# A change to a kernel

A Trainium2 kernel in raw Bass. Each change is traced through the code before it is run; then its result is given, and at the end why.

## The inputs

The reference program's inputs, by name, type and shape:

~~~text
x: float32 [1250, 512]
src: int32 [40000]
dst: int32 [40000]
edge_attr_128: float32 [40000, 128]
edge_weight: float32 [40000]
L0_gnn_wc: float32 [512, 512]
L0_gnn_wn: float32 [512, 512]
L0_gnn_bias: float32 [512]
L1_gnn_Wq: float32 [2, 512, 512]
L1_gnn_bq: float32 [2, 512]
L1_gnn_Wk: float32 [2, 512, 512]
L1_gnn_Wv: float32 [2, 512, 512]
L1_gnn_Wo: float32 [2, 512, 512]
L1_gnn_bo: float32 [2, 512]
L1_gnn_W1: float32 [2, 256, 512]
L1_gnn_b1: float32 [2, 256]
L1_gnn_W2: float32 [2, 512, 256]
L1_gnn_b2: float32 [2, 512]
L1_gnn_g1: float32 [2, 512]
L1_gnn_beta1: float32 [2, 512]
L1_gnn_g2: float32 [2, 512]
L1_gnn_beta2: float32 [2, 512]
L1_gnn_ln_g: float32 [512]
L1_gnn_ln_b: float32 [512]
L2_gnn_W: float32 [512, 512]
L2_gnn_b: float32 [512]
L3_gnn_W_edge: float32 [128, 512]
L3_gnn_b_edge: float32 [512]
L3_gnn_eps: float32 []
L3_gnn_W1: float32 [512, 1024]
L3_gnn_b1: float32 [1024]
L3_gnn_g1: float32 [1024]
L3_gnn_be1: float32 [1024]
L3_gnn_W2: float32 [1024, 512]
L3_gnn_b2: float32 [512]
L3_gnn_g2: float32 [512]
L3_gnn_be2: float32 [512]
L3_gnn_gA: float32 [512]
L3_gnn_bA: float32 [512]
L3_gnn_M1: float32 [512, 1024]
L3_gnn_M2: float32 [1024, 512]
L3_gnn_gB: float32 [512]
L3_gnn_bB: float32 [512]
~~~

## The kernel

This version passes the check below. Parts that the changes do not touch are left out, as marked.

~~~python
import collections
import concourse.bass as bass
from concourse import mybir
F32 = mybir.dt.float32
F32R = mybir.dt.float32r
F16 = mybir.dt.float16
BF16 = mybir.dt.bfloat16
I32 = mybir.dt.int32
U32 = mybir.dt.uint32
U16 = mybir.dt.uint16
ALU = mybir.AluOpType
ACT = mybir.ActivationFunctionType
AX = mybir.AxisListType.X
P = 128
# ... lines 15 to 17 left out
NB = -(-N // P)
NP = NB * P
# ... lines 20 to 36 left out
H = 8
# ... lines 38 to 71 left out
class Norm:
# ... lines 73 to 85 left out
    def invert(self, dve, me, first=0, end=None):
        me.then(dve.reciprocal(self.dev[:, first:end], self.dev[:, first:end]))
# ... lines 88 to 100 left out
def constants(pool, k, made):
    pool.memset(k.ident[:], 0.0).then_inc(made, 1)
    pool.memset(k.before[:], 1.0).then_inc(made, 1)
    pool.memset(k.ones[:], 1.0).then_inc(made, 1)
    pool.wait_ge(made, 3)
    pool.affine_select(out=k.ident[:], in_=k.ident[:], compare_op=ALU.not_equal, fill=1.0,
                       base=0, pattern=[[-1, P]], channel_multiplier=1).then_inc(made, 1)
    pool.affine_select(out=k.before[:], in_=k.before[:], compare_op=ALU.is_gt, fill=0.0,
                       base=0, pattern=[[1, P]], channel_multiplier=-1).then_inc(made, 1)
    pool.iota(k.node_row[:], pattern=[[1, NP]], base=0, channel_multiplier=0,
              allow_small_or_imprecise_dtypes=True).then_inc(made, 1)
    pool.iota(k.row128[:], pattern=[[1, P]], base=1, channel_multiplier=0,
              allow_small_or_imprecise_dtypes=True).then_inc(made, 1)
    pool.iota(k.row128f[:], pattern=[[1, P]], base=1, channel_multiplier=0,
              allow_small_or_imprecise_dtypes=True).then_inc(made, 1)
    pool.iota(k.groups_row[:], pattern=[[1, NG3]], base=0, channel_multiplier=0,
              allow_small_or_imprecise_dtypes=True).then_inc(made, 1)
    pool.iota(k.pad_rows[:], pattern=[[0, 1]], base=0, channel_multiplier=1,
              allow_small_or_imprecise_dtypes=True).then_inc(made, 1)
    pool.iota(k.tile_of[:], pattern=[[TP, TC]], base=0, channel_multiplier=1,
              allow_small_or_imprecise_dtypes=True).then_inc(made, 1)
    pool.wait_ge(made, 11)
    pool.tensor_scalar(k.pad_rows[:], k.pad_rows[:], float(last_rows(NB - 1)), 1.0, ALU.is_ge, ALU.mult).then_inc(made, 1)
    pool.iota(k.row_of_each[:], pattern=[[1, P], [0, GT]], base=1, channel_multiplier=0,
              allow_small_or_imprecise_dtypes=True).then_inc(made, 1)
# ... lines 126 to 137 left out
def sort_edges(nc, k, a):
    S = nc.alloc_semaphore
    made, cleared, loaded = S("const_made"), S("edges_cleared"), S("edges_loaded")
# ... lines 141 to 196 left out
    with nc.Block() as block:
# ... lines 198 to 216 left out
        def _(pool):
            constants(pool, k, made)
# ... lines 219 to 227 left out
        def _(dve):
# ... lines 229 to 237 left out
            dve.wait_ge(made, TILE_OF_MADE)
# ... lines 239 to 290 left out
            def columns(i):
# ... lines 292 to 347 left out
            dve.wait_ge(made, ROWS_MADE)
# ... lines 349 to 351 left out
            with dve.Fori(0, rounds) as i:
                columns(i)
# ... lines 354 to 386 left out
        def _(pe):
# ... lines 388 to 397 left out
            def sum_terms(first, end):
                for b in range(first, end):
                    pe.wait_ge(terms_made, b + 1)
                    m = pe.matmul(ps_pos, k.ident[:], prefix[:, b, :], start=(b == 0), stop=(b == NK3 - 1))
# ... lines 402 to 406 left out
            pe.wait_ge(made, TRIANGLE_MADE)
            pe.wait_ge(x_loaded, 32)
            for b in range(NB):
# ... lines 410 to 415 left out
                for c in range(KC):
                    t = pe.transpose(ps_d[:, b % DENSE, c * P:(c + 1) * P], k.alpha[:, b, c * P:(c + 1) * P], k.ident[:])
# ... lines 418 to 458 left out
            for q, part in enumerate(MOVED):
                pe.wait_ge(merged, q + 1)
                for c in range(TC):
                    t = pe.transpose(ps_d[0:TP, q, c * P:(c + 1) * P], slots[:, c * TP:(c + 1) * TP, part], k.ident[:])
# ... lines 463 to 470 left out
        def _(act):
            act.wait_ge(loaded, 48)
            act.copy(k.rec[:, :, 0], src_i[:]).then_inc(rec_copied, 1)
            act.copy(k.rec[:, :, 2], ew_s[:]).then_inc(rec_copied, 1)
            act.copy(ew_high[:], ew_s[:]).then_inc(w_high_made, 1)
            for b in range(NB):
                act.wait_ge(x_transposed, b + 1)
                act.copy(xt[:, :, b * P:(b + 1) * P], ps_d[:, b % DENSE, :].rearrange("p (c n) -> p c n", c=KC)).then_inc(xt_copied, 1)
            act.addr_align(BLOCK, offset=0, max_nops=0)
            def save(n, row, bank):
                act.wait_ge(dense_done, n + 1)
                act.copy(row, ps_d[:, bank, :]).then_inc(beta_copied, 1)
            def stage(n, u, rows):
                act.wait_ge(dense_done, n - 1)
                act.copy(xs[:, u], xt[:, :, rows]).then_inc(x_staged, 1)
# ... lines 486 to 513 left out
            act.copy(pe_w[:], ps_p[:, 3, :]).then_inc(high_copied, 1)
# ... lines 515 to 518 left out
            for q in range(len(MOVED)):
                act.wait_ge(slots_turned, q + 1)
                act.copy(turned_slots[:, q, :, :], ps_d[0:TP, q, :].rearrange("p (c n) -> p c n", c=TC)).then_inc(slots_copied, 1)
            clear(6, ACC_BY_ACT - BY_DVE_LAST)
            for q, to in enumerate((k.src_idx, k.slot_dst, k.id_idx)):
                act.wait_ge(tiles_moved, q + 1)
                act.copy(to[:], ps_p[:, q, 0:NT])
def edge_matrices(nc, k):
    S = nc.alloc_semaphore
# ... lines 528 to 534 left out
    with nc.Block() as block:
        @block.vector
        def _(dve):
            def build(g, u):
                def of_tiles(values):
                    return values[:, bass.ds(g * GT, GT)].unsqueeze(1).to_broadcast([P, P, GT])
# ... lines 541 to 548 left out
            def add(g, u):
                to = dve.value_load(k.place3[0:1, bass.ds(g, 1)], min_val=0, max_val=(NB - 1) * NP + 2 * C3)
                dve.wait_ge(added, g * 2 + 4)
                for c, acc in enumerate((acc_c, acc_a)):
                    dve.wait_ge(chunk_done, g * 2 + c + 5)
                    rows = acc[:, bass.ds(to, C3)]
                    dve.tensor_tensor(rows, k.bank[:, 2 * u + c, 0:C3], rows, ALU.add).then_inc(added, 1)
# ... lines 556 to 594 left out
class Features:
    def __init__(self, nc, k, a):
        S = nc.alloc_semaphore
        self.k, self.a = k, a
        self.staged, self.made, self.passed = S("ids_staged"), S("parts_made"), S("features_passed")
# ... lines 600 to 604 left out
    def gather(self, pool, first, groups, turn, l=None):
# ... lines 606 to 613 left out
        gate(pool, self.staged, of(turn, 2), self.passed)
        load(first)
        for g in range(first, first + groups):
# ... lines 617 to 622 left out
            pool.tensor_copy(parts[:, 0, :], rows[:, u, :]).then_inc(self.made, 1)
            gate(pool, self.made, of(2 * g + 1, 2 * LAYER_GROUPS), self.passed)
            pool.tensor_tensor(parts[:, 1, :], rows[:, u, :], parts[:, 0, :].bitcast(F32), ALU.subtract).then_inc(self.made, 1)
            gate(pool, self.made, of(2 * g + 2, 2 * LAYER_GROUPS), self.passed)
# ... lines 627 to 633 left out
def layer0(nc, k, features):
    S = nc.alloc_semaphore
# ... lines 636 to 651 left out
    with nc.Block() as block:
# ... lines 653 to 657 left out
        def _(pe):
            for s in range(NB):
                if s >= 2:
                    pe.wait_ge(at_copied, s - 1)
                for b in range(NB):
                    t = pe.transpose(k.bank[:, 4 * (s % 2) + b // 4, b % 4 * P:(b % 4 + 1) * P], k.acc_a[:, b, s * P:(s + 1) * P], k.ident[:])
# ... lines 664 to 679 left out
            for b in range(NB):
# ... lines 681 to 683 left out
                for c in range(KC):
                    t = pe.transpose(k.bank[:, b % 4, c * P:(c + 1) * P], y[:, b, c * P:(c + 1) * P], k.ident[:])
                t.then_inc(x1t_done, 1)
        @block.scalar
        def _(act):
            for s in range(NB):
# ... lines 690 to 692 left out
                act.copy(at_rows[:, s % ROWS, 0:2 * 512].rearrange("p (b n) -> p b n", n=512), k.bank[:, 4 * (s % 2):4 * (s % 2) + 2, :])
                act.copy(at_rows[:, s % ROWS, 2 * 512:NP], k.bank[:, 4 * (s % 2) + 2, 0:NP - 2 * 512]).then_inc(at_copied, 1)
# ... lines 695 to 699 left out
            for b in range(NB):
                act.wait_ge(x1t_done, b + 1)
                act.copy(k.x1t[:, :, b * P:(b + 1) * P], k.bank[:, b % 4, :].rearrange("p (c n) -> p c n", c=KC)).then_inc(x1t_copied, 1)
        @block.vector
        def _(dve):
# ... lines 705 to 747 left out
            norm.invert(dve, me)
# ... lines 749 to 769 left out
def turned(pe, k, bank, rows, j, n):
    for o in range(n):
        t = pe.transpose(k.bank[:, bank, o * P:(o + 1) * P], rows[:, o, j * P:(j + 1) * P], k.ident[:])
# ... lines 773 to 775 left out
def project(nc, k, a, l, at):
    S = at.sem
# ... lines 778 to 797 left out
    with nc.Block() as block:
# ... lines 799 to 818 left out
        def _(pe):
            def turn(j):
                pe.wait_ge(w_loaded[j], 16)
                for c in range(KC):
                    n = j * KC + c
                    if n >= 2:
                        pe.wait_ge(w_low, n - 1)
                    turned(pe, k, n % 2, rows[j], c, KC).then_inc(w_turned, 1)
            turn(0)
            turn(1)
            pe.wait_ge(v_loaded, 16 * 8)
            pe.transpose(k.bank[:, 7, 0:at.NV], at.vec_rows[0:at.NV, :], k.ident[0:at.NV, 0:at.NV]).then_inc(v_turned, 1)
# ... lines 831 to 842 left out
            turn(2)
# ... lines 844 to 851 left out
        def _(act):
            def high_part(j, c):
                act.wait_ge(w_turned, j * KC + c + 1)
                act.copy(w_in[j][:, 0, c, :], k.bank[:, (j * KC + c) % 2, :]).then_inc(w_high, 1)
            for i in range(KC):
                act.copy(x_high[:, i, :], k.x1t[:, i, :]).then_inc(x_high_made, 1)
                high_part(0, i)
            for c in range(KC):
                high_part(1, c)
# ... lines 861 to 864 left out
                    act.wait_ge(split, n // 3 - 1)
                at0, wide = EVEN[n % 3]
                act.activation(whole[:, n // 3 % 2, at0:at0 + wide], k.bank[:, 2 + n % 4, 0:wide], ACT.Identity,
                               bias=at.bq[:, n // 3:n // 3 + 1], scale=DH ** -0.5).then_inc(q_copied, 1)
            for n in range(12):
                act.wait_ge(k_done, n + 1)
                if n % 3 == 0:
                    act.wait_ge(split, n // 3 + 3)
                at0, wide = EVEN[n % 3]
                act.copy(whole[:, n // 3 % 2, at0:at0 + wide], k.bank[:, 2 + n % 4, 0:wide]).then_inc(k_copied, 1)
            for c in range(KC):
                high_part(2, c)
            act.wait_ge(split, 2 * HP)
            for b in range(NB):
                act.wait_ge(val_done, b + 1)
                for u in range(2):
                    act.copy(at.val_high(u)[:, :, b, :], k.bank[:, 2 + b % 4, :].rearrange("p (h u d) -> p h u d", u=2, d=DH)[:, :, u, :]).then_inc(v_high_made, 1)
        @block.vector
        def _(dve):
            me = Steps(nc, dve, at.sem("project_dve"))
            def low_part(j, c):
                n = j * KC + c
                dve.wait_ge(w_high, n + 1)
                dve.tensor_tensor(w_in[j][:, 1, c, :], k.bank[:, n % 2, :], w_in[j][:, 0, c, :].bitcast(F32), ALU.subtract).then_inc(w_low, 1)
            me.then(dve.memset(whole[:, :, W3E:NP], 0.0))
            for i in range(KC):
                dve.wait_ge(x_high_made, i + 1)
                dve.tensor_tensor(x_low[:, i, :], k.x1t[:, i, :], x_high[:, i, :].bitcast(F32), ALU.subtract).then_inc(x_low_made, 1)
                low_part(0, i)
            for c in range(KC):
                low_part(1, c)
            dve.wait_ge(v_turned, 1)
            dve.tensor_copy(at.vec[:], k.bank[:, 7, 0:at.NV]).then_inc(v_ready, 1)
            dve.wait_ge(v_ready, 1)
            dve.tensor_scalar(at.bq[:], at.vec[:, 0:KC], DH ** -0.5, None, ALU.mult).then_inc(bq_scaled, 1)
            for n in range(2 * HP):
                dve.wait_ge(q_copied if n < HP else k_copied, 3 * (n % HP) + 3)
                if n >= 2:
                    dve.wait_ge(saved, 32 * (n - 1))
                me.then(dve.tensor_copy(high[:, n % 2, :], whole[:, n % 2, :]))
                dve.tensor_tensor(low[:, n % 2, :], whole[:, n % 2, :], high[:, n % 2, :].bitcast(F32), ALU.subtract).then_inc(split, 1)
            for c in range(KC):
                low_part(2, c)
            for b in range(NB):
                dve.wait_ge(v_high_made, 2 * b + 2)
                for u in range(2):
                    dve.tensor_tensor(at.val_low(u)[:, :, b, :], k.bank[:, 2 + b % 4, :].rearrange("p (h u d) -> p h u d", u=2, d=DH)[:, :, u, :],
                                      at.val_high(u)[:, :, b, :].bitcast(F32), ALU.subtract).then_inc(v_low_made, 1)
BLOCKS = H * NB
THIRD = EVEN[0][1]
SCORES = 3 * THIRD
HALF = NB // 2
def score_plan():
    plan = []
    for n in range(BLOCKS):
        p = (n - (2 * NB + 5)) // (2 * NB)
        if n >= 2 * NB + 5 and (n - (2 * NB + 5)) % (2 * NB) == 0:
            plan.append(("spread", p))
        plan.append(("scores", n))
    plan.append(("spread", HP - 1))
    return plan
def attend(nc, k, a, l, at, features):
    S = at.sem
    loaded, keys, queries, queries_low = at.loaded, at.keys, at.queries, at.queries_low
    scored, taken, exp_done = S("scored"), S("scores_taken"), S("exp_done")
    pads_zeroed, turned, high_made, low_made = S("p_pads_zeroed"), S("p_turned"), S("p_high_made"), S("p_low_made")
    half_done, rest_copied, batch_added = S("pv_half_done"), S("pv_rest_copied"), S("pv_batch_added")
    inv_ready, pair_done = S("inv_ready"), S("pair_done")
    r = Region(nc, at.tiles_end, at.low_tiles_start)
    AHEAD = 3
    p = r.take("p", [P, AHEAD, NP], F32)
    p_high = r.take("pt_high", [P, 3, HALF, 2 * P], F32R)
    p_low = Region(nc, at.low_tiles_end, k.tail - 4 * KC * NP).take("pt_low", [P, 3, HALF, 2 * P], F32R)
    rest = r.take("pv_rest", [P, 2 * P], F32)
    bound = r.take("bound", [P, 4], F32)
    sums, inv = r.take("sums", [P, 2, NB, 2], F32), r.take("inv_s", [P, 2, NB, 2], F32)
    features.places(r, "1", ATTEND_GROUPS)
    flat = k.bank[:].rearrange("p b n -> p (b n)")
    plan = score_plan()
    place = {item: i for i, item in enumerate(plan)}
# ... lines 945 to 952 stand in the diff
        return v0, DH - v0, at.agg[v0:v0 + DH, h // 2, at0:at0 + 2 * P], slice(m % 2 * 2 * P, (m % 2 + 1) * 2 * P)
    at.wo_rows_at(at.val_start + 4 * NB * P * (H - 3))
    spread_all = Region(nc, at.val_start + 4 * NB * P, at.temps).take("inv_spread", [P, HP, NB, P], F32)
    def spread_inv(pair):
        return spread_all[:, pair, :, :]
    with nc.Block() as block:
        @block.gpsimd
        def _(pool):
            features.gather(pool, FIRST_GROUPS, ATTEND_GROUPS, 2, l)
        @block.sync
        def _(sp):
            for h in range(1, H):
                if h >= 2:
                    sp.wait_ge(scored, place["scores", (h - 1) * NB - 1] + 1)
                at.load_tiles(sp, h)
            sp.wait_ge(half_done, 2 * HALF * (H - 1))
            at.load_wo(sp, 0)
        @block.tensor
        def _(pe):
            def scores(n):
                h, b = n // NB, n % NB
                u = h % 2
                if b == 0:
                    for j in range(6):
                        pe.wait_ge(loaded[u][j], 16 * (h // 2 + 1))
                i = place["scores", n]
                if i:
                    pe.wait_ge(taken, i)
                for c in range(3):
                    at0 = c * THIRD
                    to = k.bank[:, c, 0:THIRD]
                    pe.matmul(to, queries[:, u, b * P:(b + 1) * P], keys[:, u, at0:at0 + THIRD], start=True, stop=False)
                    m = pe.matmul(to, queries_low[:, u, b * P:(b + 1) * P], keys[:, u, at0:at0 + THIRD], start=False, stop=True)
                m.then_inc(scored, 1)
            def spread(pair):
# ... lines 988 to 1002 stand in the diff
                pe.wait_ge(low_made, 2 * (2 * m + 1) + u + 1)
                if u == 0 and m:
                    pe.wait_ge(batch_added, m)
                to = k.bank[:, 3, m % 2 * 2 * P:(m % 2 + 1) * 2 * P]
                for j in range(HALF):
                    v, slot = at.val[:, h, u * HALF + j, :], (2 * m + u) % 3
                    pe.matmul(to, v, p_high[:, slot, j, :], start=(u == 0 and j == 0), stop=False)
                    x = pe.matmul(to, v, p_low[:, slot, j, :], start=False, stop=(u == 1 and j == HALF - 1))
                x.then_inc(half_done, 1)
            following = iter(plan)
# ... lines 1013 to 1028 stand in the diff
        def _(act):
            def exp(n):
                act.wait_ge(taken, place["scores", n] + 1)
                if n == 0:
                    act.wait_ge(pads_zeroed, 1)
                rows = p[:, n % AHEAD, 0:SCORES]
                act.activation(rows, rows, ACT.Exp, bias=bound[:, n % 4:n % 4 + 1], scale=-1.0,
                               accum_out=sums[:, n // (2 * NB) % 2, n % NB, n // NB % 2:n // NB % 2 + 1]).then_inc(exp_done, 1)
            def high_part(n, u):
                act.wait_ge(turned, 2 * n + u + 1)
# ... lines 1039 to 1045 stand in the diff
                    act.wait_ge(batch_added, m)
                v0, s0, _, columns = batch_rows(m)
                act.copy(rest[v0:v0 + DH, :], k.bank[s0:s0 + DH, 3, columns]).then_inc(rest_copied, 1)
# ... lines 1049 to 1058 stand in the diff
        @block.vector
        def _(dve):
            me = Steps(nc, dve, at.sem("attend_dve"))
            def take(n):
                i = place["scores", n]
                dve.wait_ge(scored, i + 1)
                if n >= AHEAD:
                    dve.wait_ge(turned, 2 * (n - AHEAD) + 2)
                dve.tensor_tensor_reduce(out=thirds(p[:, n % AHEAD, :]), in0=k.bank[:, 0:3, 0:THIRD], in1=thirds(k.log_counts[:, n % NB, :]),
                                         scale=-1.0, scalar=-NEVER / 2, op0=ALU.add, op1=ALU.min, accum_out=bound[:, n % 4:n % 4 + 1]).then_inc(taken, 1)
# ... lines 1069 to 1075 stand in the diff
                v0, _, rows, columns = batch_rows(m)
                dve.tensor_tensor(rows, k.bank[v0:v0 + DH, 3, columns], rest[v0:v0 + DH, :], ALU.add).then_inc(batch_added, 1)
            def invert(pair):
                dve.wait_ge(exp_done, 2 * NB * (pair + 1))
                me.then(dve.tensor_scalar(inv[:, pair % 2], sums[:, pair % 2], 1e-16, None, ALU.add))
                me.then(dve.reciprocal(inv[:, pair % 2], inv[:, pair % 2]))
                dve.tensor_copy(spread_inv(pair).rearrange("p b (u d) -> p b u d", u=2), inv[:, pair % 2].unsqueeze(3).to_broadcast([P, NB, 2, DH])).then_inc(inv_ready, 1)
            def divide(pair):
                dve.wait_ge(batch_added, 2 * HALF * (pair + 1))
                i = place["spread", pair]
                dve.wait_ge(scored, i + 1)
                rows = at.agg[:, pair, :]
                dve.tensor_tensor(rows, rows, flat[:, 0:NP], ALU.mult).then_inc(taken, 1)
            dve.memset(p[:, :, SCORES:NP], 0.0).then_inc(pads_zeroed, 1)
            following = iter(plan)
# ... lines 1091 to 1108 stand in the diff
    S = at.sem
    w_loaded, rows, w_turned, w_copied = at.wo_loaded, at.wo_rows, S("wo12_turned"), S("wo12_copied")
    o_done, o_added, f_done, f_added, h_done, h_copied = S("o_done"), S("o_added"), S("f_done"), S("f_added"), S("h_done"), S("h_copied")
    var_ready, dev_ready, x_ready = S("bn_var_ready"), S("bn_dev_ready"), S("bn_x_ready")
    r = Region(nc, at.wo_rows_end, at.wq_at)
    wo = r.take("wo_in", [P, KC, D], F32)
    w1 = r.take("w1_in", [P, KC, FF], F32)
    w2 = r.take("w2_in", [P, FF // P, D], F32)
    norm = Norm(nc, r, "bn", KC)
    scale, shift = r.take("bn_scale", [P, KC], F32), r.take("bn_shift", [P, KC], F32)
    hid = r.take("hidden", [P, FF // P, NP], F32)
    FP = FF // P
    OTHERS = 4
    features.places(r, "2", LAYER_GROUPS - ATTEND_GROUPS)
    turns = [(0, c, KC, wo[:, c, :]) for c in range(KC)] + [(1, c, FP, w1[:, c, :]) for c in range(KC)] + [(2, c, KC, w2[:, c, :]) for c in range(FP)]
    with nc.Block() as block:
        @block.gpsimd
        def _(pool):
            features.gather(pool, FIRST_GROUPS + ATTEND_GROUPS, LAYER_GROUPS - ATTEND_GROUPS, 3, l)
        @block.sync
        def _(sp):
            for j in (1, 2):
                at.load_wo(sp, j)
            if following:
                following.load_w(sp, following.wq_rows, 0)
        @block.tensor
        def _(pe):
            def turn(first, end):
                for n, (j, c, o, to) in list(enumerate(turns))[first:end]:
                    if c == 0:
                        pe.wait_ge(w_loaded[j], 16)
                    if n >= 2:
                        pe.wait_ge(w_copied, n - 1)
                    turned(pe, k, n % 2, rows[j], c, o).then_inc(w_turned, 1)
            def product(w, x, inputs, outputs, done, free, arrive=None, others=None):
                for n in range(3 * outputs):
                    o, c = n // 3, WIDE[n % 3]
                    if others and n == OTHERS:
                        turn(*others)
                    if n >= 4:
                        pe.wait_ge(free, n - 3)
                    for i in range(inputs):
                        if arrive and n == 0:
                            pe.wait_ge(arrive, i + 1)
                        m = pe.matmul(k.bank[:, 2 + n % 4, 0:C3], w[:, i, o * P:(o + 1) * P], x[:, i, c:c + C3],
                                      start=(i == 0), stop=(i == inputs - 1))
                    m.then_inc(done, 1)
            turn(0, KC)
            pe.wait_ge(w_copied, KC)
            product(wo, at.agg, KC, KC, o_done, o_added, others=(KC, len(turns)))
            pe.wait_ge(w_copied, len(turns))
            pe.wait_ge(o_added, 9)
            product(w1, k.x1t, KC, FP, h_done, h_copied, x_ready)
            pe.wait_ge(h_copied, 3 * FP)
            product(w2, hid, FP, KC, f_done, f_added)
        @block.scalar
        def _(act):
            def copies(first, end):
                for n, (j, c, o, to) in list(enumerate(turns))[first:end]:
                    act.wait_ge(w_turned, n + 1)
                    act.copy(to, k.bank[:, n % 2, 0:o * P]).then_inc(w_copied, 1)
            def root(turn, o):
                act.wait_ge(var_ready, turn * KC + o + 1)
                act.sqrt(norm.dev[:, o:o + 1], norm.var[:, o:o + 1]).then_inc(dev_ready, 1)
            copies(0, KC)
            for o in range(KC):
                root(0, o)
                if o == 0:
                    copies(KC, len(turns))
            for n in range(3 * FP):
                act.wait_ge(h_done, n + 1)
                c = WIDE[n % 3]
                act.activation(hid[:, n // 3, c:c + C3], k.bank[:, 2 + n % 4, 0:C3], ACT.Relu,
                               bias=at.vec[:, at.B1 + n // 3:at.B1 + n // 3 + 1]).then_inc(h_copied, 1)
            for o in range(KC):
                root(1, o)
        @block.vector
        def _(dve):
            me = Steps(nc, dve, at.sem("finish_dve"))
            def add_and_norm(done, added, bias, gain, beta, turn):
                def normalise(o):
                    dve.wait_ge(dev_ready, turn * KC + o + 1)
                    norm.invert(dve, me, o, o + 1)
# ... lines 1192 to 1210 left out
def layer_state(nc, k, a, l):
# ... lines 1212 to 1237 left out
    def load_tiles(sp, h):
        u, pair = h % 2, h // 2
        rows = slice(DH * u, DH * (u + 1))
        for j, (to, kind) in enumerate(((at.keys[0:DH, u, :], 2), (at.keys[DH:P, u, :], 3),
                                        (at.queries[0:DH, u, :], 0), (at.queries[DH:P, u, :], 0),
                                        (at.queries_low[0:DH, u, :], 1), (at.queries_low[DH:P, u, :], 1))):
            sp.dma_start(to.bitcast(F32), k.qk_dram[kind, pair, rows, :]).then_inc(at.loaded[u][j], 16)
# ... lines 1245 to 1270 left out
def layer2(nc, k, a):
    S = nc.alloc_semaphore
# ... lines 1273 to 1298 left out
    with nc.Block() as block:
# ... lines 1300 to 1337 left out
        def _(pe):
            for b in range(NB):
                if b >= 4:
                    pe.wait_ge(z_copied, b - 3)
                for c in range(KC):
                    t = pe.transpose(k.bank[:, b % 4, c * P:(c + 1) * P], k.x1t[:, c, b * P:(b + 1) * P], k.ident[:])
                t.then_inc(turned_back, 1)
            pe.wait_ge(w_loaded, 16)
            for first, end in BATCHES:
                for b in range(first, end):
# ... lines 1348 to 1350 left out
                    for c in range(KC):
                        t = pe.transpose(k.bank[:, b % 4, c * P:(c + 1) * P], z[:, b, c * P:(c + 1) * P], k.ident[:])
# ... lines 1353 to 1368 left out
        def _(act):
            def copy_back(first, end):
                for b in range(first, end):
                    act.wait_ge(turned_back, b + 1)
                    act.copy(z[:, b, :], k.bank[:, b % 4, :]).then_inc(z_copied, 1)
# ... lines 1374 to 1381 left out
            def copy_turned(b):
                act.wait_ge(x2t_done, b + 1)
                act.copy(xt[:, :, b * P:(b + 1) * P], k.bank[:, b % 4, :].rearrange("p (c n) -> p c n", c=KC)).then_inc(x2t_copied, 1)
# ... lines 1385 to 1388 left out
            def split_weights(b):
# ... lines 1390 to 1392 left out
                act.copy(weights[:, b % TILES, 0], raw[:, b % TILES]).then_inc(at_high_made, 1)
# ... lines 1394 to 1420 left out
        def _(dve):
# ... lines 1422 to 1425 left out
            for n, (first, end) in enumerate(BATCHES):
# ... lines 1427 to 1436 left out
                norms[0].invert(dve, me, first, end)
# ... lines 1438 to 1443 left out
                norms[1].invert(dve, me, first, end)
# ... lines 1445 to 1455 left out
            for n, (first, end) in enumerate(last_batches):
# ... lines 1457 to 1468 left out
                norms[2].invert(dve, me, first, end)
# ... lines 1470 to 1478 left out
def edge_messages(nc, k, a):
    S = nc.alloc_semaphore
# ... lines 1481 to 1499 left out
    with nc.Block() as block:
# ... lines 1501 to 1522 left out
        def _(pe):
            def turn(i, u, first=False):
                if not first:
                    pe.wait_ge(e_copied, (i * 2 + u) * 2)
                pe.wait_ge(got_e[u], i * 16 + 16)
                for q in range(2):
                    for j in range(GT):
                        t = pe.matmul(k.bank[:, q, j * P:(j + 1) * P], ea[:, u, q, j, :], ident_r[:], start=True, stop=True)
                    t.then_inc(turned_e, 1)
# ... lines 1532 to 1554 left out
            turn(0, 0, True)
            turn(0, 1)
            embed(0, 0)
            with pe.Fori(0, NG // 2 - 1) as i:
                turn(i + 1, 0)
                embed(i, 1)
                collect(i, 0)
                turn(i + 1, 1)
# ... lines 1563 to 1568 left out
        def _(act):
            def copy_turned(i, u, first=False):
# ... lines 1571 to 1573 left out
                for q in range(2):
                    act.wait_ge(turned_e, g * 2 + q + 1)
                    act.copy(et[:, u, q, :], k.bank[:, q, :]).then_inc(e_copied, 1)
# ... lines 1577 to 1608 left out
        def _(dve):
# ... lines 1610 to 1638 left out
            dve.tensor_copy(ident_r[:], k.ident[:]).then_inc(w_split, 1)
# ... lines 1640 to 1653 left out
def widen(nc, k, a):
    S = nc.alloc_semaphore
# ... lines 1656 to 1672 left out
    for n, (_, end) in enumerate(BATCHES):
        for half in range(2):
            at = min(end + 1 + half, NB) + 2 * KC * n + KC * half
            plan[at:at] = [("turn", n, c) for c in range(KC * half, KC * half + KC)]
    turns = [item[1:] for item in plan if item[0] == "turn"]
    with nc.Block() as block:
# ... lines 1679 to 1692 left out
        def _(pe):
            for b in range(NB):
# ... lines 1695 to 1697 left out
                for c in range(KC):
                    t = pe.transpose(k.bank[:, b % 4, c * P:(c + 1) * P], h[:, b, c * P:(c + 1) * P], k.ident[:])
                t.then_inc(h_turned, 1)
            pe.wait_ge(vec_loaded, 32)
            pe.transpose(k.bank[:, 7, 0:4 * KC], vec_rows[:], k.ident[0:4 * KC, 0:4 * KC]).then_inc(vec_turned, 1)
# ... lines 1703 to 1707 left out
            for item in plan:
# ... lines 1709 to 1716 left out
                else:
# ... lines 1718 to 1721 left out
                    for b in range(first, end):
                        t = pe.transpose(k.bank[:, n % 4, (b - first) * P:(b - first + 1) * P], wide[:, b, item[2] * P:(item[2] + 1) * P], k.ident[:])
# ... lines 1724 to 1726 left out
        def _(act):
            for b in range(NB):
                if 4 <= b < 4 + KC:
                    act.wait_ge(w_loaded[b - 4], 16)
                    act.copy(w[:, 0, b - 4, :], raw[:, b - 4, :]).then_inc(w_high, 1)
                act.wait_ge(h_turned, b + 1)
                act.copy(k.wide_t[:, b, 0, 0:KC, :], k.bank[:, b % 4, :].rearrange("p (c n) -> p c n", c=KC)).then_inc(h_high, 1)
# ... lines 1734 to 1746 left out
        def _(dve):
# ... lines 1748 to 1766 left out
            def normalise(batch):
                first, end = BATCHES[batch]
                dve.wait_ge(dev_ready, batch + 1)
                norm.invert(dve, me, first, end)
# ... lines 1771 to 1773 left out
            for item in plan:
                if item[0] == "turn":
# ... lines 1776 to 1792 left out
def finish_model(nc, k, a, out):
    S = nc.alloc_semaphore
# ... lines 1795 to 1840 left out
    order += [("turn", b) for b in range(4)]
    order += [("first", 3), ("second", 2), ("second", 3), ("first", 4), ("piece", 0), ("piece", 1), ("turn", 4), ("turn", 5), ("piece", 2),
              ("turn", 6), ("turn", 7), ("second", 4), ("piece", 3), ("piece", 4), ("turn", 8), ("piece", 5), ("turn", 9)]
# ... lines 1844 to 1852 left out
    with nc.Block() as block:
# ... lines 1854 to 1897 left out
        def _(pe):
# ... lines 1899 to 1901 left out
            def turn(b):
                pe.wait_ge(result[0], b + 1)
                if b < len(TURNS):
                    pe.wait_ge(added[0], TURNS[-1] + 1)
                else:
                    pe.wait_ge(h_low, b - 1)
                for c in range(KC):
                    t = pe.transpose(k.bank[:, TURNS[b % 2], c * P:(c + 1) * P], y[:, b, c * P:(c + 1) * P], k.ident[:])
                t.then_inc(h_turned, 1)
# ... lines 1911 to 1924 left out
            for b in range(NB):
# ... lines 1926 to 1928 left out
                if b in (6, 7):
                    turn(2 * b - 12)
                    turn(2 * b - 11)
            for kind, n in order:
                if kind == "turn" and n >= 4:
                    turn(n)
# ... lines 1935 to 1947 left out
        def _(act):
# ... lines 1949 to 1952 left out
            for j in range(KC):
                act.wait_ge(w_loaded[j], 16)
                act.copy(w[:, 0, 2 * j:2 * j + 2, :], raw[:, 2 * j:2 * j + 2, :]).then_inc(w_high, 1)
            for kind, n in order:
# ... lines 1957 to 1961 left out
                elif kind == "second":
# ... lines 1963 to 1967 left out
                    if n == 0:
                        act.wait_ge(w_low, KC)
                        for c in range(KC):
                            act.wait_ge(m1_loaded[c], 16)
                            act.copy(m1[:, 0, c, :], m1_raw[:, c, :]).then_inc(m1_high, 1)
                elif kind == "turn":
# ... lines 1974 to 1979 left out
                    act.copy(turned_rows(n)[:, 0], turned_full[:, n % 2]).then_inc(h_high, 1)
                elif kind == "piece":
# ... lines 1982 to 1991 left out
                    if n < KC:
                        act.wait_ge(done[0], NB)
                        act.wait_ge(m2_loaded[n], 16)
                        act.copy(w[:, 0, 2 * n:2 * n + 2, :], m2_raw[:, 2 * n:2 * n + 2, :]).then_inc(m2_high, 1)
# ... lines 1996 to 1998 left out
        def _(dve):
            me = Steps(nc, dve, "finish_model_dve")
            def first_norm(which, span, step):
# ... lines 2002 to 2010 left out
                norm.invert(dve, me, first, end)
# ... lines 2012 to 2016 left out
            def second_norm(which, span, step):
# ... lines 2018 to 2024 left out
                norm.invert(dve, me, first, end)
# ... lines 2026 to 2035 left out
            for kind, n in order:
# ... lines 2037 to 2040 left out
                elif kind == "turn":
# ... lines 2042 to 2059 left out
def program(nc, a, out):
# ... lines 2061 to 2067 left out
    k.bank = nc.alloc_psum_tensor("bank", [P, 8, 512], F32)
    r = Region(nc, ARENA, ARENA_END)
    k.ident = r.take("ident", [P, P], F32)
# ... lines 2071 to 2079 left out
    k.before = r.take("before", [P, P], F32)
# ... lines 2081 to 2148 left out
~~~

## The check

Each version is built for the chip and then run in the instruction-level simulator with its race detector on. The run must end, and the outputs must be finite and agree with the reference within bounds. A version can fail by a data race, a semaphore race, a deadlock, NaN or inf, wrong values, a read of memory that it has not written, or a refusal by the build. The simulator fills memory that was never written with NaN and refuses most reads of bytes that still belong to an earlier tile.

## Change 1, to the kernel above

~~~diff
--- before.py
+++ after.py
@@ -945,8 +945,9 @@
     steps = BLOCKS + 2
     def thirds(rows):
         return rows[:, 0:SCORES].rearrange("p (c n) -> p c n", n=THIRD)
-    def unit(u):
-        return flat[:, (4 + 2 * u) * 512:(4 + 2 * u) * 512 + HALF * P]
+    UNITS = 3
+    def unit(i):
+        return flat[:, 4 * 512 + i % UNITS * HALF * P:4 * 512 + (i % UNITS + 1) * HALF * P]
     def batch_rows(m):
         h, at0 = m // HALF, m % HALF * 2 * P
         v0 = DH * (h % 2)
@@ -988,15 +989,16 @@
                 pe.wait_ge(inv_ready, pair + 1)
                 pe.wait_ge(taken, place["spread", pair])
                 for b in range(NB):
-                    m = pe.matmul(flat[:, b * P:(b + 1) * P], spread_inv(pair)[:, b, :], k.ident[:], start=True, stop=True)
-                m.then_inc(scored, 1)
+                    t = pe.transpose(flat[:, b * P:(b + 1) * P], spread_inv(pair)[:, b, :], k.ident[:])
+                t.then_inc(scored, 1)
             def turn(n, u):
                 if u == 0:
                     pe.wait_ge(exp_done, n + 1)
-                if n:
-                    pe.wait_ge(low_made, 2 * (n - 1) + u + 1)
+                i = 2 * n + u
+                if i >= UNITS:
+                    pe.wait_ge(low_made, i - UNITS + 1)
                 for j in range(HALF):
-                    t = pe.transpose(unit(u)[:, j * P:(j + 1) * P], p[:, n % AHEAD, (u * HALF + j) * P:(u * HALF + j + 1) * P], k.ident[:])
+                    t = pe.transpose(unit(i)[:, j * P:(j + 1) * P], p[:, n % AHEAD, (u * HALF + j) * P:(u * HALF + j + 1) * P], k.ident[:])
                 t.then_inc(turned, 1)
             def values(m, u):
                 h = m // HALF
@@ -1013,16 +1015,18 @@
             for item in range(AHEAD):
                 scores(next(following)[1])
             for n in range(steps):
-                if n >= 2:
-                    values((n - 2) // 2, n % 2)
                 if n < BLOCKS:
                     turn(n, 0)
-                    turn(n, 1)
                 if n + AHEAD < BLOCKS:
                     kind, i = next(following)
                     if kind == "spread":
                         spread(i)
                         kind, i = next(following)
+                if n >= 2:
+                    values((n - 2) // 2, n % 2)
+                if n < BLOCKS:
+                    turn(n, 1)
+                if n + AHEAD < BLOCKS:
                     scores(i)
             spread(HP - 1)
         @block.scalar
@@ -1039,7 +1043,7 @@
                 made = 2 * (n // 2) + u
                 if n % 2 == 0 and made >= 3:
                     act.wait_ge(half_done, made - 2)
-                act.copy(p_high[:, made % 3, :, n % 2 * P:(n % 2 + 1) * P], unit(u).rearrange("p (j n) -> p j n", n=P)).then_inc(high_made, 1)
+                act.copy(p_high[:, made % 3, :, n % 2 * P:(n % 2 + 1) * P], unit(2 * n + u).rearrange("p (j n) -> p j n", n=P)).then_inc(high_made, 1)
             def copy_rest(m):
                 act.wait_ge(half_done, 2 * m + 2)
                 if m:
@@ -1049,10 +1053,11 @@
             exp(0)
             exp(1)
             for n in range(steps):
+                if n < BLOCKS:
+                    high_part(n, 0)
                 if n >= 3 and n % 2 == 1:
                     copy_rest((n - 3) // 2)
                 if n < BLOCKS:
-                    high_part(n, 0)
                     high_part(n, 1)
                 if n + 2 < BLOCKS:
                     exp(n + 2)
@@ -1069,7 +1074,7 @@
             def low_part(n, u):
                 dve.wait_ge(high_made, 2 * n + u + 1)
                 made, columns = 2 * (n // 2) + u, slice(n % 2 * P, (n % 2 + 1) * P)
-                dve.tensor_tensor(p_low[:, made % 3, :, columns], unit(u).rearrange("p (j n) -> p j n", n=P),
+                dve.tensor_tensor(p_low[:, made % 3, :, columns], unit(2 * n + u).rearrange("p (j n) -> p j n", n=P),
                                   p_high[:, made % 3, :, columns].bitcast(F32), ALU.subtract).then_inc(low_made, 1)
             def add(m):
                 dve.wait_ge(rest_copied, m + 1)
@@ -1091,18 +1096,20 @@
             for item in range(AHEAD):
                 take(next(following)[1])
             for n in range(steps):
-                if n >= 3 and n % 2 == 1:
-                    add((n - 3) // 2)
-                if n < BLOCKS:
-                    low_part(n, 0)
-                    low_part(n, 1)
-                if n > 1 and n % (2 * NB) == 1:
-                    invert(n // (2 * NB) - 1)
                 if n + AHEAD < BLOCKS:
                     kind, i = next(following)
                     if kind == "spread":
                         divide(i)
                         kind, i = next(following)
+                if n < BLOCKS:
+                    low_part(n, 0)
+                if n >= 3 and n % 2 == 1:
+                    add((n - 3) // 2)
+                if n < BLOCKS:
+                    low_part(n, 1)
+                if n > 1 and n % (2 * NB) == 1:
+                    invert(n // (2 * NB) - 1)
+                if n + AHEAD < BLOCKS:
                     take(i)
             divide(HP - 1)
 def finish_layer(nc, k, a, l, at, features, following):
~~~

### Trace

1. The diff, hunk by hunk.
- Hunk 1: `unit(u)` (two units at banks 4 and 6) becomes `unit(i)`, three units packed from `4 * 512` with stride `HALF * P`. Touches PSUM banks 4 to 7.
- Hunk 2: `spread` uses `pe.transpose` in place of a matmul against `k.ident`. `turn` writes `unit(2n+u)` and waits on `low_made >= i - 2`.
- Hunk 3: the PE step order becomes turn(n,0), spread, values, turn(n,1), scores.
- Hunk 4: `high_part` reads `unit(2 * n + u)`.
- Hunk 5: the ACT order becomes high_part(n,0), copy_rest, high_part(n,1), exp.
- Hunk 6: `low_part` reads `unit(2 * n + u)`.
- Hunk 7: the DVE order becomes divide, low_part(n,0), add, low_part(n,1), invert, take.

2. Sizes. N is left out, but `("turn", 9)` in `finish_model` and `k.bank[:, 4 * (s % 2) + 2, 0:NP - 2 * 512]` fit NB = 10, NP = 1280. Then HALF = 5, HALF·P = 640, BLOCKS = 80, steps = 82. The old units were columns 2048–2687 (banks 4, 5) and 3072–3711 (banks 6, 7), so they shared no bank.

3. New units in `flat`, 512 fp32 columns per bank.
- unit 0: 2048–2687, bank 4 whole and bank 5 columns 0–127.
- unit 1: 2688–3327, bank 5 columns 128–511 (j = 0, 1, 2) and bank 6 columns 0–255 (j = 3, 4).
- unit 2: 3328–3967, bank 6 columns 256–511 and bank 7 columns 0–383.
The end 3968 is below 4096, so nothing is out of bounds. Each transpose starts at a multiple of 128 and stays inside one bank. Units 0 and 1 now share bank 5; units 1 and 2 share bank 6. All accesses cover 128 partitions, so every quadrant is involved.

4. Are the bytes of one unit ordered? turn i waits `low_made >= i - UNITS + 1`, so low_part i−3, the last reader of that unit, has finished. low_part waits `high_made >= 2 * n + u + 1`, and high_part waits `turned >= 2 * n + u + 1`. For i = 3, PE waits low_made ≥ 1 before rewriting unit 0. For i = 159 it waits for 157, and unit 159 % 3 = 0 was last used by i = 156, the 157th increment. Byte reuse is closed by that wait.

5. Are the banks ordered between neighbouring units? The Trainium skill, PSUM — Partial Sum Buffer, states that two different engines on one bank × quadrant at once raise a collision even at disjoint columns, reads against reads included, and that guarding must be by bank. Step n = 0 on PE:
- turn(0,0) waits `exp_done >= 1`, writes unit 0 (j = 4 lands in bank 5), and raises turned to 1.
- The plan item is a scores item, since the first spread comes before n = 25, and n < 2 skips values.
- turn(0,1) has i = 1 < UNITS and u = 1, so it has no wait at all. Its j = 0, 1, 2 write bank 5 columns 128–511.
- ACT `high_part(0, 0)` waits only `turned >= 1`; the `half_done` wait needs made ≥ 3. It reads unit 0, bank 5 columns 0–127 included.
Nothing orders PE's write of bank 5 in turn(0,1) against ACT's read of bank 5. This is a PSUM bank conflict in the first step of the first `attend`.

6. The same pattern continues.
- DVE `low_part(0, 0)` waits high_made ≥ 1 and reads banks 4, 5. ACT `high_part(0, 1)` waits turned ≥ 2 and reads banks 5, 6, with no wait on low_made: ACT read against DVE read on bank 5.
- turn(1,0), i = 2, waits only exp_done ≥ 2 and writes bank 6 while high_part(0,1) and low_part(0,1) read unit 1 in bank 6.
- Middle trip, i = 40 (unit 1): the wait is low_made ≥ 38, which covers i = 37, while readers of i = 39 (unit 0, bank 5) and i = 38 (unit 2, bank 6) are unordered.
In the old code the two units sat in separate banks, so these pairs did not meet.

7. Spread as a transpose. The old matmul gave lhsT.T @ ident, the transpose of `spread_inv(pair)[:, b, :]`. The new call has F32 input, F32 `k.ident` and F32 PSUM output, in the form `transpose(out, in_, identity)`. Blocks of 128 columns stay within banks 0–2. The waits `inv_ready >= pair + 1` and `taken >= place["spread", pair]` and the increment on the last instruction are kept. The value is unchanged.

8. Deadlock in ordinary steps?
- PE step n: turn(n,0) needs low_made ≥ 2n−2, from DVE step n−2.
- values(m,u) at n = 2m+2+u needs low_made ≥ 4m+3+u. For u = 0 that is low_part(n−1,0); for u = 1 it is low_part(n−2,1). `batch_added >= m` comes from add(m−1) at DVE step n−1.
- turn(n,1) needs low_made ≥ 2n−1, low_part(n−1,0).
- ACT copy_rest at odd n needs half_done ≥ n−1, given by values in PE step n, which needs only earlier steps.
- high_part's `half_done >= made - 2`: n = 2, u = 1 needs 1, from values(0,0) in PE step 2, issued before turn(2,1). For u = 0, n = 4 needs 2, from step 3.
- take(n+3) needs turned ≥ 2n+2 and its scores, both in PE step n.
No cycle appears.

9. Deadlock at a spread step? Pair 0 sits before scores 25, so n = 22. PE spread needs inv_ready ≥ 1 from invert at DVE step 21, which needs exp_done ≥ 20, from ACT step 17. It also needs taken ≥ 25, from take(24) at the end of DVE step 21. DVE divide(0), now first in step 22, needs batch_added ≥ 10, add(9) at step 21, and scored ≥ 26 from that spread. PE's scores(25) then waits taken ≥ 26 from divide. The final `divide(HP - 1)` needs batch_added ≥ 40, add(39) at n = 81, the last step. All counts are reached.

10. Bank 3 and the slots. copy_rest(m) still waits `half_done >= 2 * m + 2`, add waits `rest_copied >= m + 1`, and values(m+1,0) waits `batch_added >= m + 1`, so bank 3 stays serial. A p_high or p_low slot is rewritten only after `half_done >= made - 2`, with p_low following through high_made. Each semaphore keeps one incrementing engine and its order of increments.

11. Weighing. Shapes, bounds, byte reuse and semaphore counts hold, and no hang was found. The fault is the packing at stride 640: neighbouring units share banks 5 and 6, and no wait separates PE writes, ACT reads and DVE reads there. It is unordered on every schedule, first at turn(0,1) against high_part(0,0) in bank 5. The forecast is a data race of the PSUM bank conflict kind; a pass would need the detector to judge by bytes only.

Verdict before the run: it fails with a data race (chance of passing: 17 in 100).

### Result

The version failed with a data race.

~~~text
PsumBankConflict: PSUM bank conflict (core 0): Activation READ(bank) and the earlier PE WRITE(bank) both use PSUM bank 5, partitions 0-31, and nothing orders them: the earlier instruction is PE instruction #4247 and engine Activation is only synchronized with PE instructions through #4244.
Prior Instruction I-4348 :  PE Matmult out=[dt.float32@bank_set+2944:[[4096, 128], [1, 128]]] in=[dt.float32@ident_49_set:[[128, 128], [1, 128]], dt.float32@p_3458_set+896:[[3840, 128], [1, 128]]] start_tensor_calc=True stop_tensor_calc=True is_transpose=True tile_size=(128, 128) tile_position=(0, 0) 
Current Instruction I-6933 : ACT TensorCopy wait:S[p_turned_0]>=1 out=[dt.float32r@pt_high_3459_set:[[3840, 128], [256, 5], [1, 128]]] in=[dt.float32@bank_set+2048:[[4096, 128], [1, 640]]]  update:S[p_high_made_0]++1
~~~

## Trying a fix

Step 5 found it: `turn(0,1)` is the earlier PE WRITE at `bank_set+2944`, its j = 2 block in bank 5, and `high_part(0, 0)` is the ACT READ of 640 columns from `bank_set+2048`, held only by `p_turned_0` >= 1. A repair must give each unit whole banks; banks 4 to 7 hold two.

~~~diff
--- before.py
+++ after.py
@@ -946,7 +946,7 @@
     def thirds(rows):
         return rows[:, 0:SCORES].rearrange("p (c n) -> p c n", n=THIRD)
-    UNITS = 3
+    UNITS = 2
     def unit(i):
-        return flat[:, 4 * 512 + i % UNITS * HALF * P:4 * 512 + (i % UNITS + 1) * HALF * P]
+        return flat[:, (4 + 2 * (i % UNITS)) * 512:(4 + 2 * (i % UNITS)) * 512 + HALF * P]
     def batch_rows(m):
         h, at0 = m // HALF, m % HALF * 2 * P
~~~

Units start at banks 4 and 6 and share none. `turn` now waits for `low_made >= i - 1`, hence for the last reader of its own two banks. In step n those counts, 2n-1 and 2n, come from DVE step n-1, so the new engine orders form no cycle. The reordered steps and the transposing `spread` stay. The remaining risk is a second fault hidden behind the first, which the recounted waits do not show. Chance of passing: 90 in 100.

The patched version passed the check.

The run confirms that whole banks for each unit, with the existing waits, clear the simulator's check; the patched version was not run on a chip. The patch cures the fault. It gives up the third unit, so `turn` again waits for the reader two units back; the new engine orders and the transposing `spread` stay. The try says that a repair must give each unit whole banks, which is too strong. The packed layout could also be kept if the `low_made` wait in `turn` were raised until it covers the readers of the neighbours that share a bank. That version was not run.

## Why change 1 failed

The deciding rule is in the Trainium skill, PSUM — Partial Sum Buffer: two engines must not touch one bank × quadrant unordered, even at different addresses. On a chip (not run), an overlap would raise `PSUM_COLLISION` and give the reader wrong data.

Before the change, each unit had two banks to itself, and `turn` waited on `low_made` for the last reader of the same unit. A wait for the reuse of the bytes was therefore also a wait for the banks.

The trace in hindsight. Step 5 decided it, and step 3's ranges recount correctly. Step 2 inferred NB = 10 with N left out; the message confirms it, since the row step 3840 of `p` is 3 · 1280. The result settles step 11's doubt: for PSUM accesses by different engines the detector judges by bank and quadrant, not bytes. The further pairs of step 6 were not reported, as the run stopped first. The patched version differs only in the unit layout and in `UNITS`, which also raises the count in the `low_made` wait of `turn` by one. It passed in the simulator, in line with steps 7 to 10.

To carry over. When PSUM buffers used in rotation are repacked, list the banks and the 32-partition quadrants that each one spans. Then check that accesses by different engines are ordered on every bank × quadrant that two buffers share, not only on the reuse of the same bytes.
